# A change to a kernel

A Trainium2 kernel in raw Bass. Each change is traced through the code before it is run; then its result is given, and at the end why.

## The inputs

The reference program's inputs, by name, type and shape:

~~~text
x: float32 [8, 112, 256]
ctx_512: float32 [8, 375, 128]
mask_BxSxS_ik0: int32 [8, 112, 112]
mask_Bx1xS2_if1: int32 [8, 1, 375]
L0_xattn_Wq: float32 [256, 256]
L0_xattn_bq: float32 [256]
L0_xattn_Wk: float32 [128, 256]
L0_xattn_bk: float32 [256]
L0_xattn_Wv: float32 [128, 256]
L0_xattn_bv: float32 [256]
L0_xattn_Wo: float32 [256, 256]
L0_xattn_bo: float32 [256]
L1_xattn_Wq: float32 [256, 256]
L1_xattn_bq: float32 [256]
L1_xattn_Wk: float32 [128, 256]
L1_xattn_bk: float32 [256]
L1_xattn_Wv: float32 [128, 256]
L1_xattn_bv: float32 [256]
L1_xattn_gamma: float32 [256]
L1_xattn_beta: float32 [256]
L2_xattn_Wq: float32 [256, 256]
L2_xattn_bq: float32 [256]
L2_xattn_Wk: float32 [128, 256]
L2_xattn_bk: float32 [256]
L2_xattn_Wv: float32 [128, 256]
L2_xattn_bv: float32 [256]
L2_xattn_Wo: float32 [256, 256]
L2_xattn_bo: float32 [256]
L3_xattn_norm_g: float32 [256]
L3_xattn_norm_b: float32 [256]
L3_xattn_sa_kv: float32 [6, 256, 2048]
L3_xattn_sa_q: float32 [6, 256, 1024]
L3_xattn_sa_ow: float32 [6, 1024, 256]
L3_xattn_sa_ob: float32 [6, 256]
L3_xattn_ca_kv: float32 [6, 128, 2048]
L3_xattn_ca_q: float32 [6, 256, 1024]
L3_xattn_ca_ow: float32 [6, 1024, 256]
L3_xattn_ca_ob: float32 [6, 256]
L3_xattn_ff_w1: float32 [6, 256, 1024]
L3_xattn_ff_b1: float32 [6, 1024]
L3_xattn_ff_w2: float32 [6, 1024, 256]
L3_xattn_ff_b2: float32 [6, 256]
L3_xattn_pre_g: float32 [6, 256]
L3_xattn_pre_b: float32 [6, 256]
~~~

## The kernel

This version passes the check below. Parts that the changes do not touch are left out, as marked.

~~~python
import concourse.bass as bass
from concourse import mybir
from contextlib import ExitStack
def attention_layers(nc, x, ctx_nat, ctx_tr, self_mask, ctx_mask, front, dec, out):
    f32, f32r, i32 = mybir.dt.float32, mybir.dt.float32r, mybir.dt.int32
    ALU, ACT, AX = mybir.AluOpType, mybir.ActivationFunctionType, mybir.AxisListType
    ds = bass.ds
    B, S, E = x.shape
    _, S2, C = ctx_nat.shape
    L, _, HDIM = dec["sa_q"].shape
    P = 128
    EK = E // P
    D = 64
    H = HDIM // D
    HC = HDIM // P
    FC = dec["ff_w1"].shape[2] // P
    NB = 2
    PAIRS = B // NB
    T2 = NB * S
    KJ = 3
    KR = S2 // KJ
    G = 4
    GB = H // G
    SG = NB * GB
    NH = NB * H
    V2 = HDIM // 512
    S2E = S2 + S2 % 2
    FRONT_SCALE = float(E) ** -0.5
    SCALE = float(D) ** -0.5
    MASKED = -1.0e9 / SCALE
    NU = 2
    ROUNDS = PAIRS // NU
    assert B == ROUNDS * NU * NB
# ... lines 34 to 62 stand in the diff
            if self.part == START:
                return ROUNDS * FRONT[name]
            return ROUNDS * FRONT[name] + BETWEEN.get(name, 0) + self.it * MAIN[name]
        def at(self, name, k):
            return self.base(name) + k
        def emptied(self, name, k):
            return self.base(name) + k + 1
        def next(self, name):
            self.n[name] = self.n.get(name, 0) + 1
            return self.n[name] - 1
        def check(self):
# ... lines 74 to 79 stand in the diff
            return scope.enter_context(nc.sbuf_tensor(name, shape, dt))
        def in_one_place(name, name_r, shape, dt=f32, dt_r=f32r):
# ... lines 82 to 84 left out
        def sem(name):
            return scope.enter_context(nc.semaphore(name))
# ... lines 87 to 93 stand in the diff
        ctx_parts = sb("ctx_parts", [P, 2, NB, S2E], f32r)
        w_q = sb("w_q", [P, EK, HDIM])
        w_kv = sb("w_kv", [P, EK, 2 * HDIM])
# ... lines 97 to 101 left out
        f_1 = sb("f_1", [P, EK, FC * P])
        f_2 = sb("f_2", [P, FC, E])
        f_b1 = sb("f_b1", [P, FC])
        norm = sb("norm", [P, 2, EK])
        pre = sb("pre", [P, 2, EK])
        o_bias = sb("o_bias", [S, 3, E])
        tw = sb("tw", [S, NB, E])
        stats = sb("stats", [S, NB, 6])
# ... lines 110 to 114 left out
        tnT = sb("tnT", [P, EK, T2])
        tnT_next = sb("tnT_next", [P, EK, T2])
        kT = sb("kT", [P, HC, T2])
# ... lines 118 to 124 stand in the diff
        tn, tn_next = (qcT[0:S, :, :].rearrange("p h t -> p (h t)")[:, n:n + NB * E].rearrange("p (b e) -> p b e", b=NB)
                       for n in (0, FC * T2))
        cT = qcT
        hT = qcT[:, 0:FC, :]
        prob = sb("prob", [KR, PROBS, G * S])
        probT = sb("probT", [KR, 2, KJ, G * S])
        negmax = sb("negmax", [P, G * SG + NH])
# ... lines 132 to 138 stand in the diff
        fw = [q_flat[:, 0:FW], q_flat[:, FW:2 * FW], oT[:, :, :].rearrange("p c t -> p (c t)")[:, 0:FW]]
        fwq = [a[:, 0:EK * E].rearrange("p (k n) -> p k n", k=EK) for a in fw]
# ... lines 141 to 155 left out
        four = c_q[:, :, :].rearrange("p k n -> p (k n)")
# ... lines 157 to 159 left out
        banks = {n: scope.enter_context(nc.psum_tensor(n, [P, 512], f32))
                 for n in ("proj0", "proj1", "score0", "score1", "tr0", "tr1", "sum0", "sum1")}
        ready = {n: sem(f"{n}_ready") for n in banks}
        taken = {n: sem(f"{n}_taken") for n in banks if "score" not in n}
# ... lines 164 to 171 left out
        smask_used = sem("smask_used")
        cbias_written = sem("cbias_written")
        front_done = sem("front_done")
        loaded = {n: sem(f"{n}_loaded") for n in
                  ("w_q", "w_kv", "w_o", "c_q", "c_kT", "c_v", "c_o", "f_1", "f_2", "small")}
        dve_step = sem("dve_step")
# ... lines 178 to 181 left out
        tn_ready = sem("tn_ready")
        resid_ready = sem("resid_ready")
        negmax_ready = sem("negmax_ready")
        exp_ready = sem("exp_ready")
        rtotal_ready = sem("rtotal_ready")
        prob_ready = sem("prob_ready")
# ... lines 188 to 196 left out
        def _(sp):
# ... lines 198 to 283 left out
                    sp.sem_inc(loaded["w_q"], 16)
                    sp.sem_inc(loaded["w_kv"], 16)
# ... lines 286 to 300 left out
            sp.dma_start(out.rearrange("b s e -> s b e"), t_all[:, :, :]).then_inc(stored, 16)
            sp.wait_ge(stored, 16)
        @block.gpsimd
        def _(pool):
            pool.memset(ident[:, :], 0.0).then_inc(setup_ids, 1)
# ... lines 306 to 312 stand in the diff
            pool.tensor_copy(ctx_parts[:, :, :, S2:S2E], kT[:, 0, 0:2 * NB * (S2E - S2)]
# ... lines 314 to 318 left out
            def inverse_std(at, which, u=0):
                k = at.next("stats")
                pool.wait_ge(stats_ready, at.at("stats", k + 1))
                pool.tensor_tensor(veps[:, u], mv2[:, u, :, 1], eps[:, which, :], ALU.add).then_inc(pool_step, 1)
                pool.wait_ge(pool_step, at.at("pool", at.next("pool") + 1))
                pool.tensor_tensor(rstd2[:, u], veps[:, u], minus_half[:, :], ALU.pow).then_inc(rstd_ready, 1)
            def add_bias(bias, tw=tw):
                pool.tensor_tensor(tw[:, :, :], tw[:, :, :], bias.unsqueeze(1).broadcast_to([S, NB, E]), ALU.add)\
                    .then_inc(resid_ready, 1)
            pool.wait_ge(rows_loaded, 16 * ROW_DMAS)
            with pool.Fori(0, ROUNDS) as i:
                at = Place(FRONT_LOOP, i)
                for u in range(NU):
                    pool.wait_ge(ready["proj0"], at.at("proj0", u + 1))
                    add_bias(fbias[0:S, 0, :], ftw[u])
                for u in range(NU):
                    inverse_std(at, 1, u)
                for u in range(NU):
# ... lines 337 to 352 stand in the diff
                    pool.wait_ge(loaded["small"], (l + 1) * (16 * SMALL))
# ... lines 354 to 381 stand in the diff
            def fill(at, name):
                if name in taken:
                    pe.wait_ge(taken[name], at.emptied(name, at.next(name)))
# ... lines 385 to 511 left out
            def normed(at, n, name, a=tn):
                pe.wait_ge(tn_ready, at.at("tn", NB * (n + 1)))
                transposes_of(at, a, name)
            def projected(at, name, w, m, c):
                project(at, name, [w[:, k, c * P:(c + 1) * P] for k in range(EK)], [m[:, k, :] for k in range(EK)])
            def chunked(at, w, m, chunks):
                for c in chunks:
                    projected(at, f"proj{c % 2}", w, m, c)
            def emptied(at, *names):
                for name in names:
                    pe.wait_ge(taken[name], at.emptied(name, at.n[name]))
            def values(at, banks_of_values):
                for i in banks_of_values:
                    b, n = i // V2, i % V2
                    col = HDIM + n * 512
# ... lines 527 to 540 stand in the diff
                        ins = pe.matmul(banks[f"score{h}"][0:S, n * S:(n + 1) * S], qT[rows, c + n, b * S:(b + 1) * S],
                                        kT[rows, c + n, b * S:(b + 1) * S], start=True, stop=True)
# ... lines 543 to 564 stand in the diff
            emptied(at, "proj0")
            pe.wait_ge(loaded["w_kv"], 16)
            values(at, range(NB * V2))
            pe.wait_ge(loaded["w_q"], 16)
# ... lines 569 to 578 stand in the diff
                    it = l * PAIRS + p
                    next_layer = (it + 1) // PAIRS
# ... lines 581 to 611 stand in the diff
                    for n in range(0, HC + 4, 2):
                        if n < HC:
# ... lines 614 to 629 left out
                    pe.wait_ge(split_ready, it + 1)
                    for t in range(NH + CA_LAG + SUM_LAG):
                        if t < NH:
                            b, h = t // H, t % H
                            if b == 0 and h % 4 < 2:
# ... lines 635 to 648 stand in the diff
                                                   ident[0:S, 0:S])
                            done(ins, f"tr{i % 2}")
                        if 0 <= t - CA_LAG - SUM_LAG < NH and (t - CA_LAG - SUM_LAG) % G == G - 1:
# ... lines 652 to 658 stand in the diff
                    for c in range(HC):
                        if c % 2 == 0:
                            g = SUM_CA + GB + c // 2
                            pe.wait_ge(taken[f"sum{g % 2}"], at.emptied(f"sum{g % 2}", g // 2 + 1))
                        bank = fill(at, f"proj{c % 2}")
                        for n in range(2):
                            h = 2 * c + n
# ... lines 666 to 689 stand in the diff
            def filled(at, name):
                act.wait_ge(ready[name], at.at(name, at.next(name) + 1))
                return banks[name]
            def copy(o, i):
                return act.activation(o, i, ACT.Copy)
            def plus(o, i, bias):
                return act.activation(o, i, ACT.Identity, bias=bias)
            def softmax_row(at, k, o, i, scale, col):
                act.wait_ge(negmax_ready, at.at("negmax", k + 1))
                act.activation(o, i, ACT.Exp, bias=negmax[0:S, col:col + 1], scale=scale,
                               accum_out=total[0:S, col:col + 1]).then_inc(exp_ready, 1)
            act.wait_ge(setup_done, 1)
            with act.Fori(0, ROUNDS) as i:
                at = Place(FRONT_LOOP, i)
                for n in range(3):
# ... lines 705 to 743 left out
                    if n != 1:
                        for u in range(NU):
                            bank = filled(at, "proj0")
                            plus(faT[u][:, 0, :], bank[:, 0:T2], fcol[:, n, 2, 0:1]).then_inc(taken["proj0"], 1)
            def normed(at, o, scale_bias, name):
                bank = filled(at, name)
                for k in range(EK):
# ... lines 751 to 817 stand in the diff
                        act.wait_ge(ready[name], at.at(name, QC[name] + c // 2 + 1))
# ... lines 819 to 829 left out
                    for t in range(NH + CA_LAG + SUM_LAG):
                        if 0 <= t - CA_LAG < NH and (t - CA_LAG) % 2 == 0:
                            i = t - CA_LAG
                            if i % G == 0:
                                g = SUM_CA + i // G
                                act.wait_ge(ready[f"sum{g % 2}"], at.at(f"sum{g % 2}", g // 2))
                            bank = filled(at, "tr0")
# ... lines 837 to 845 stand in the diff
                            bank = filled(at, "sum0")
                            copy(cT[:, h:h + G, b * S:(b + 1) * S], bank[:, 0:G * S].rearrange("p (h s) -> p h s", h=G))\
# ... lines 848 to 863 stand in the diff
            def filled(at, name):
                dve.wait_ge(ready[name], at.at(name, at.next(name) + 1))
                return banks[name]
            def gate(s, value):
                dve.wait_ge(s, value)
                dve.sem_inc(passed, 1)
# ... lines 870 to 872 left out
            def linked(at):
                gate(dve_step, at.at("dve", at.next("dve") + 1))
# ... lines 875 to 950 left out
                        dve.tensor_copy(fcT[u][:, S:T2], bank[:, 0:S]).then_inc(taken["sum1"], 1)
# ... lines 952 to 982 left out
            def normed(at, a, o=tn):
                wait_rstd(at)
                for b in range(NB):
                    normalise(o[:, b, :], a, b).then_inc(tn_ready, 1)
            def chunk(at, o, n):
                bank = filled(at, "proj1")
                dve.tensor_copy(o, bank[0:o.shape[0], 0:n]).then_inc(taken["proj1"], 1)
            def values(at, b):
# ... lines 991 to 1023 stand in the diff
            at = Place(START)
            new_smask(0)
            first = t_all[:, 0:NB, :]
            statistics(at, first)
# ... lines 1028 to 1039 stand in the diff
            at.check()
            with dve.Fori(0, L) as l:
                with dve.Fori(0, PAIRS) as p:
                    it = l * PAIRS + p
                    at = Place(MAIN_LOOP, it)
                    next_tokens = t_all[:, ds((p + 2) % PAIRS * NB, NB), :]
                    def residual(o, with_statistics=True, between=None):
                        dve.wait_ge(resid_ready, at.at("resid", at.next("resid") + 1))
                        for b, name in enumerate(("sum1", "proj1")):
                            if between and b == 1:
                                between()
                            bank = filled(at, name)
                            dve.tensor_tensor(o[:, b, :], bank[0:S, 0:E], tw[:, b, :], ALU.add).then_inc(taken[name], 1)
                            if with_statistics:
                                dve.wait_ge(taken[name], at.emptied(name, at.n[name]))
# ... lines 1055 to 1078 stand in the diff
                    gate(cbias_written, it + 1)
                    residual(tw)
# ... lines 1081 to 1086 stand in the diff
                        columns = slice(first, first + G - 1, 2)
                        dve.wait_ge(high_ready, at.at("high", c + 1))
# ... lines 1089 to 1093 left out
                            dve.tensor_copy(qcaT[:, n, :], bank[:, 0:T2]).then_inc(taken["sum1"], 1)
# ... lines 1095 to 1098 left out
                    for t in range(NH + CA_LAG + SUM_LAG):
                        if t < NH:
# ... lines 1101 to 1115 stand in the diff
                            if i % G == 1:
                                g = SUM_CA + i // G
                                dve.wait_ge(ready[f"sum{g % 2}"], at.at(f"sum{g % 2}", g // 2))
                            bank = filled(at, "tr1")
                            dve.tensor_copy(probT[:, i // G % 2, :, i % G * S:(i % G + 1) * S],
                                            bank[0:KR, 0:KJ * S].rearrange("p (j s) -> p j s", j=KJ)).then_inc(taken["tr1"], 1)
                        if 0 <= t - CA_LAG - SUM_LAG < NH and (t - CA_LAG - SUM_LAG) % (2 * G) == 2 * G - 1:
                            g = (t - CA_LAG - SUM_LAG) // G
                            b, h = g // GB, g % GB * G
# ... lines 1125 to 1157 stand in the diff
_COLUMNS = ("bq", "bk", "bv", "ff_b1", "pre_g", "pre_b", "norm_g", "norm_b")
_FRONT = [["Wq", "bq", "Wk", "bk", "Wv", "bv", "Wo", "bo"], ["Wq", "bq", "Wk", "bk", "Wv", "bv", "gamma", "beta"],
# ... lines 1160 to 1188 left out
~~~

## The check

Each version is built for the chip and then run in the instruction-level simulator with its race detector on. The run must end, and the outputs must be finite and agree with the reference within bounds. A version can fail by a data race, a semaphore race, a deadlock, NaN or inf, wrong values, a read of memory that it has not written, or a refusal by the build. The simulator fills memory that was never written with NaN and refuses most reads of bytes that still belong to an earlier tile.

## Change 1, to the kernel above

~~~diff
--- before.py
+++ after.py
@@ -34,29 +34,34 @@
     FRONT = {"proj0": 14 * NU, "proj1": 14 * NU, "score0": 3 * NU, "score1": 3 * NU, "tr0": 2 * NU, "tr1": 2 * NU,
              "sum0": 3 * NU, "sum1": 3 * NU, "stats": NU, "tn": NU, "resid": 2 * NU, "negmax": 3 * NB * NU,
              "exp": 3 * NB * NU, "prob": 3 * NB * NU, "rtotal": 0, "dve": (4 * NB + 3) * NU, "pool": NU, "high": 0}
+    SELF_MASKED = -1.0e30
     HALF = HC // 2
-    SA_OUT = HALF
-    CA_OUT = 1 + V2 + 3 * HALF
-    Q_END = CA_OUT + 1 + HC // 2
-    FF_OUT = Q_END + FC // 2
+    SA_OUT = 0
+    QC = {"proj0": V2, "proj1": 1 + V2}
+    Q_END = 1 + V2 + HALF + HC
+    CA_OUT = Q_END + HALF
+    FF_OUT = CA_OUT + 1 + FC // 2
     CA_LAG = 4
     SUM_LAG = 2
     PROBS = 6
-    EARLY = SG // 2
     DUOS = SG // 2
-    QC = {"proj0": HALF + V2, "proj1": HALF + 1 + V2}
-    SUM_Q = DUOS + 2
+    KEY_STEPS = {t: c for c, t in enumerate((1, 2, 3, 4, 6, 8, 10, 12))}
+    QUERY_STEPS = {t: c for c, t in enumerate((14, 16, 18, 20, NH + 2, NH + 3, NH + 4, NH + 5))}
+    SUM_Q = 2
     SUM_CA = SUM_Q + HC
-    MAIN = {"proj0": FF_OUT - 2, "proj1": FF_OUT + 1, "score0": (SG + NH) // 2, "score1": (SG + NH) // 2,
-            "tr0": (SG + NH) // 2, "tr1": (SG + NH) // 2, "sum0": DUOS // 2 + HALF + NH // G // 2 + 3,
-            "sum1": DUOS // 2 + HALF + NH // G // 2 + 3,
+    MAIN = {"proj0": V2 + HALF + HC + HALF + 1 + FC // 2 + 1, "proj1": FF_OUT + 1, "score0": (SG + NH) // 2,
+            "score1": (SG + NH) // 2, "tr0": (SG + NH) // 2, "tr1": (SG + NH) // 2,
+            "sum0": 1 + HALF + NH // G // 2 + DUOS // 2, "sum1": 1 + HALF + NH // G // 2 + 1 + DUOS // 2 + 1,
             "stats": 3, "tn": 3 * NB, "resid": 3, "negmax": SG + NH, "exp": SG + NH,
-            "prob": SG + NH, "rtotal": SG + NH, "dve": 3 + 2 * SG, "pool": 4, "high": HC}
-    BETWEEN = {"proj0": 2 + V2 + HC, "proj1": V2 + HC, "stats": 2, "tn": 2 * NB, "dve": 2 + 2 * EARLY, "pool": 2}
+            "prob": SG + NH, "rtotal": SG + NH, "dve": 3, "pool": 4, "high": HC}
+    BETWEEN = {"proj0": 2 + V2 + HC, "proj1": V2 + HC, "score0": SG // 2, "score1": SG // 2, "tr0": SG // 2, "tr1": SG // 2,
+               "sum0": DUOS // 2, "sum1": DUOS // 2, "stats": 2, "tn": 2 * NB, "negmax": SG, "exp": SG, "prob": SG,
+               "rtotal": SG, "dve": 2, "pool": 2}
     FRONT_LOOP, START, MAIN_LOOP = range(3)
     class Place:
         def __init__(self, part, it=0):
             self.part, self.it, self.n = part, it, {}
+            self.self_0 = NH if part == 2 else 0
         def base(self, name):
             if self.part == FRONT_LOOP:
                 return self.it * FRONT[name]
@@ -74,6 +79,8 @@
             want = (FRONT, BETWEEN, MAIN)[self.part]
             for name, n in self.n.items():
                 assert n == want[name], (name, n, want[name])
+    def heads_of(duo):
+        return duo // (DUOS // NB), duo % (DUOS // NB) * G
     scope = ExitStack()
     with scope:
         def sb(name, shape, dt=f32):
@@ -87,7 +94,6 @@
         ident = sb("ident", [P, P])
         eps = sb("eps", [S, 2, NB])
         minus_half = sb("minus_half", [S, NB])
-        masked = sb("masked", [S, 1])
         t_all = sb("t_all", [S, B, E])
         ctxT = sb("ctxT", [P, B * S2])
         ctxN = sb("ctxN", [KR, NB, KJ, C])
@@ -118,7 +124,7 @@
         v_all = sb("v", [P, NB * HDIM])
         v = v_all[0:S, :].rearrange("p (b n) -> p b n", b=NB)
         oT = sb("oT", [P, HC, T2])
-        qT = oT
+        qT = sb("qT", [P, HC, T2])
         qcaT = oT
         qcT, qc_high = in_one_place("qcT", "qc_high", [P, H, T2])
         before_low, qc_low = in_one_place("before_low", "qc_low", [P, H, T2])
@@ -132,7 +138,7 @@
         total = sb("total", [P, G * SG + NH])
         rtotal = sb("rtotal", [P, G * SG + NH])
         smask = sb("smask", [S, NB, S], i32)
-        smask0 = sb("smask0", [S, NB, S], i32)
+        sbias = sb("sbias", [S, NB, S])
         cmask, cbias = in_one_place("cmask", "cbias", [S, NB, S2], i32, f32)
         FW = 2 * EK * E + 2 * E
         q_flat = qcT[:, :, :].rearrange("p h t -> p (h t)")
@@ -306,7 +312,6 @@
             pool.memset(eps[:, 0, :], 1e-5)
             pool.memset(eps[:, 1, :], 1e-6)
             pool.memset(minus_half[:, :], -0.5)
-            pool.memset(masked[:, :], MASKED)
             pool.memset(cbias[:, :, :], 0.0)
             pool.memset(kT[:, 0, :], 0.0).then_inc(setup_ids, 1)
             pool.wait_ge(setup_ids, 2)
@@ -337,16 +342,17 @@
                     pool.wait_ge(ready["proj0"], at.at("proj0", 9 * NU + u + 1))
                     add_bias(fbias[0:S, 1, :], ftw[u])
             def normalise_group(at, g):
-                pr = prob[0:S, g % PROBS, :].rearrange("p (h k) -> p h k", h=G)
-                pool.wait_ge(rtotal_ready, at.at("rtotal", g + 1))
+                k = at.self_0 + g
+                pr = prob[0:S, k % PROBS, :].rearrange("p (h k) -> p h k", h=G)
+                pool.wait_ge(rtotal_ready, at.at("rtotal", k + 1))
                 pool.tensor_tensor(pr, pr, rtotal[0:S, G * g:G * g + G].unsqueeze(2).broadcast_to([S, G, S]), ALU.mult)\
                     .then_inc(prob_ready, 1)
             at = Place(START)
             inverse_std(at, 0)
+            for g in range(SG):
+                normalise_group(at, g)
             inverse_std(at, 0)
             at.check()
-            for g in range(EARLY):
-                normalise_group(Place(MAIN_LOOP), g)
             with pool.Fori(0, L) as l:
                 with pool.Fori(0, PAIRS) as p:
                     at = Place(MAIN_LOOP, l * PAIRS + p)
@@ -354,28 +360,29 @@
                     pool.wait_ge(taken["proj1"], at.emptied("proj1", 0))
                     pool.tensor_tensor(tw[:, :, :], t_all[:, ds(p * NB, NB), :],
                                        o_bias[:, 0, :].unsqueeze(1).broadcast_to([S, NB, E]), ALU.add).then_inc(resid_ready, 1)
-                    for g in range(EARLY, SG):
-                        normalise_group(at, g)
                     whole = ctxT[:, ds(p * (NB * S2), NB * S2)].rearrange("p (b s) -> p b s", b=NB)
                     pool.tensor_copy(ctx_parts[:, 0, :, 0:S2], whole).then_inc(pool_step, 1)
                     pool.wait_ge(pool_step, at.at("pool", at.next("pool") + 1))
                     pool.sem_inc(pool_passed, 1)
                     pool.tensor_tensor(ctx_parts[:, 1, :, 0:S2], whole, ctx_parts[:, 0, :, 0:S2].bitcast(f32), ALU.subtract)\
                         .then_inc(split_ready, 1)
-                    for n in (1, 2):
-                        inverse_std(at, 0)
-                        pool.wait_ge(tn_ready, at.at("tn", NB * n))
-                        add_bias(o_bias[:, n, :])
-                        if n == 1:
-                            for i in range(NH):
-                                row = prob[0:S, i % PROBS, 0:S2]
-                                pool.wait_ge(rtotal_ready, at.at("rtotal", SG + i + 1))
-                                pool.tensor_tensor(row, row, rtotal[0:S, G * SG + i:G * SG + i + 1].broadcast_to([S, S2]),
-                                                   ALU.mult).then_inc(prob_ready, 1)
-                    for g in range(EARLY):
-                        if g == 2:
-                            inverse_std(at, 0)
-                        normalise_group(Place(MAIN_LOOP, l * PAIRS + p + 1), g)
+                    inverse_std(at, 0)
+                    pool.wait_ge(tn_ready, at.at("tn", NB))
+                    add_bias(o_bias[:, 1, :])
+                    for i in range(NH):
+                        row = prob[0:S, i % PROBS, 0:S2]
+                        pool.wait_ge(rtotal_ready, at.at("rtotal", i + 1))
+                        pool.tensor_tensor(row, row, rtotal[0:S, G * SG + i:G * SG + i + 1].broadcast_to([S, S2]),
+                                           ALU.mult).then_inc(prob_ready, 1)
+                    for g in range(4):
+                        normalise_group(at, g)
+                    inverse_std(at, 0)
+                    pool.wait_ge(tn_ready, at.at("tn", 2 * NB))
+                    add_bias(o_bias[:, 2, :])
+                    for g in range(4, 7):
+                        normalise_group(at, g)
+                    inverse_std(at, 0)
+                    normalise_group(at, 7)
                     at.check()
         @block.tensor
         def _(pe):
@@ -527,14 +534,9 @@
                     project(at, f"proj{n % 2}", [tnT_next[:, k, b * S:(b + 1) * S] for k in range(EK)],
                             [w_kv[:, k, col:col + 512] for k in range(EK)])
             OUT_SLOTS = ("sum1", "proj1")
-            def heads_of(duo):
-                return duo // (DUOS // NB), duo % (DUOS // NB) * G
             def self_scores(at, duo):
                 b, c = heads_of(duo)
-                if duo == 0:
-                    pe.wait_ge(negmax_ready, at.base("negmax"))
-                else:
-                    pe.wait_ge(exp_ready, at.at("exp", 2 * duo))
+                pe.wait_ge(negmax_ready, at.at("negmax", at.self_0 + 2 * duo))
                 for n in range(G):
                     for h in range(2):
                         rows = slice(h * D, (h + 1) * D)
@@ -543,22 +545,23 @@
                         if n == G - 1:
                             done(ins, f"score{h}")
             def self_transposes(at, g):
-                pe.wait_ge(prob_ready, at.at("prob", g + 1))
+                k = at.self_0 + g
+                pe.wait_ge(prob_ready, at.at("prob", k + 1))
                 bank = fill(at, f"tr{g % 2}")
                 for h in range(G):
-                    ins = pe.transpose(bank[0:S, h * S:(h + 1) * S], prob[0:S, g % PROBS, h * S:(h + 1) * S],
+                    ins = pe.transpose(bank[0:S, h * S:(h + 1) * S], prob[0:S, k % PROBS, h * S:(h + 1) * S],
                                        ident[0:S, 0:S])
                 done(ins, f"tr{g % 2}")
             def self_sums(at, duo):
                 b, c = heads_of(duo)
                 for h in range(2):
-                    pe.wait_ge(taken[f"tr{h}"], at.emptied(f"tr{h}", duo + 1))
+                    pe.wait_ge(taken[f"tr{h}"], at.emptied(f"tr{h}", at.self_0 // 2 + duo + 1))
                 bank = fill(at, f"sum{duo % 2}")
                 for n in range(G):
                     for h in range(2):
                         col = (2 * (c + n) + h) * D
                         ins = pe.matmul(bank[h * D:(h + 1) * D, n * S:(n + 1) * S], v[:, b, col:col + D],
-                                        probT[0:S, h, 0, n * S:(n + 1) * S], start=True, stop=True)
+                                        probT[0:S, h, duo % 2, n * S:(n + 1) * S], start=True, stop=True)
                 done(ins, f"sum{duo % 2}")
             at = Place(START)
             normed(at, 0, "proj0")
@@ -569,10 +572,23 @@
             chunked(at, w_q, tnT_next, range(HC))
             chunked(at, w_kv, tnT_next, range(HC))
             emptied(at, "proj0", "proj1")
-            for duo in range(EARLY // 2):
-                self_scores(Place(MAIN_LOOP), duo)
+            self_scores(at, 0)
+            self_scores(at, 1)
+            self_transposes(at, 0)
+            self_transposes(at, 1)
+            self_scores(at, 2)
+            self_sums(at, 0)
+            self_transposes(at, 2)
+            self_transposes(at, 3)
+            self_scores(at, 3)
+            self_sums(at, 1)
+            self_transposes(at, 4)
+            self_transposes(at, 5)
+            self_sums(at, 2)
+            self_transposes(at, 6)
+            self_transposes(at, 7)
+            self_sums(at, 3)
             normed(at, 1, "proj0", tn_next)
-            emptied(at, "proj0")
             at.check()
             with pe.Fori(0, L) as l:
                 with pe.Fori(0, PAIRS) as p:
@@ -581,31 +597,16 @@
                     at = Place(MAIN_LOOP, it)
                     def weights(name):
                         pe.wait_ge(loaded[name], (l + 1) * 16)
-                    self_transposes(at, 0)
-                    self_transposes(at, 1)
-                    self_scores(at, 2)
-                    self_sums(at, 0)
-                    self_transposes(at, 2)
-                    self_transposes(at, 3)
+                    pe.wait_ge(taken["proj0"], at.emptied("proj0", 0))
                     pe.wait_ge(loaded["w_kv"], (next_layer + 1) * 16)
-                    chunked(at, w_kv, tnT_next, (0, 1))
-                    self_sums(at, 1)
-                    chunked(at, w_kv, tnT_next, (2, 3))
-                    self_scores(at, 3)
-                    self_transposes(at, 4)
-                    self_transposes(at, 5)
-                    chunked(at, w_kv, tnT_next, (4, 5))
-                    self_sums(at, 2)
-                    chunked(at, w_kv, tnT_next, (6, 7))
-                    self_transposes(at, 6)
-                    self_transposes(at, 7)
-                    self_sums(at, 3)
-                    emptied(at, "sum0", "sum1")
+                    values(at, (0,))
+                    for i in range(2):
+                        pe.wait_ge(taken[f"sum{i}"], at.emptied(f"sum{i}", 0))
                     weights("w_o")
                     out_rows(at, [oT[:, c, :] for c in range(HC)], [w_o[:, c, :] for c in range(HC)], slots=OUT_SLOTS)
-                    values(at, range(NB * V2 - 1))
+                    values(at, (1, 2))
                     normed(at, 0, "sum0")
-                    values(at, range(NB * V2 - 1, NB * V2))
+                    values(at, (3,))
                     weights("c_q")
                     emptied(at, "sum0")
                     weights("c_kT")
@@ -635,14 +636,26 @@
                                 name = f"proj{h % 2}"
                                 pe.wait_ge(taken[name], at.emptied(name, fills[name] - HALF + h // 4 + 1))
                             if t < 2:
-                                pe.wait_ge(exp_ready, at.at("exp", SG))
+                                pe.wait_ge(negmax_ready, at.base("negmax"))
                             else:
-                                pe.wait_ge(negmax_ready, at.at("negmax", SG + t - 1))
+                                pe.wait_ge(negmax_ready, at.at("negmax", t - 1))
                             high, low = (a[:, h, b * S:(b + 1) * S] for a in (qc_high, qc_low))
                             project(at, f"score{t % 2}", [high, high, low], [ctx_parts[:, n, b, :] for n in (0, 1, 0)])
+                        if t in KEY_STEPS:
+                            c = KEY_STEPS[t]
+                            projected(at, f"proj{c % 2}", w_kv, tnT_next, c)
+                        if t == NH + 1:
+                            for i in range(2):
+                                pe.wait_ge(taken[f"proj{i}"], at.emptied(f"proj{i}", at.n[f"proj{i}"]))
+                            self_scores(at, 0)
+                        if t in QUERY_STEPS:
+                            c = QUERY_STEPS[t]
+                            if c == 0:
+                                pe.wait_ge(loaded["w_q"], (next_layer + 1) * 16)
+                            projected(at, f"proj{c % 2}", w_q, tnT_next, c)
                         if 0 <= t - CA_LAG < NH:
                             i = t - CA_LAG
-                            pe.wait_ge(prob_ready, at.at("prob", SG + i + 1))
+                            pe.wait_ge(prob_ready, at.at("prob", i + 1))
                             bank = fill(at, f"tr{i % 2}")
                             for j in range(KJ):
                                 ins = pe.transpose(bank[0:KR, j * S:(j + 1) * S], prob[0:S, i % PROBS, j * KR:(j + 1) * KR],
@@ -652,7 +665,7 @@
                             g = (t - CA_LAG - SUM_LAG) // G
                             b = g // GB
                             for i in range(2):
-                                pe.wait_ge(taken[f"tr{i}"], at.emptied(f"tr{i}", (SG + G * (g + 1)) // 2))
+                                pe.wait_ge(taken[f"tr{i}"], at.emptied(f"tr{i}", G * (g + 1) // 2))
                             project(at, f"sum{g % 2}", [ctxN[:, b, j, :] for j in range(KJ)],
                                     [probT[:, g % 2, j, :] for j in range(KJ)])
                     weights("c_v")
@@ -666,24 +679,34 @@
                             ins = pe.matmul(bank[n * D:(n + 1) * D, 0:T2], c_v[:, h * D:(h + 1) * D], cT[:, h, :],
                                             start=True, stop=True)
                         done(ins, f"proj{c % 2}")
+                    self_scores(at, 1)
                     weights("c_o")
                     out_rows(at, [oT[:, c, :] for c in range(HC)], [c_o[:, c, :] for c in range(HC)], written=True,
                              slots=OUT_SLOTS)
-                    pe.wait_ge(loaded["w_q"], (next_layer + 1) * 16)
-                    chunked(at, w_q, tnT_next, range(HC - 1))
-                    normed(at, 1, "sum0")
-                    chunked(at, w_q, tnT_next, range(HC - 1, HC))
-                    early = Place(MAIN_LOOP, it + 1)
-                    emptied(at, "proj0", "proj1")
-                    self_scores(early, 0)
+                    self_transposes(at, 0)
+                    self_transposes(at, 1)
+                    self_scores(at, 2)
+                    self_sums(at, 0)
+                    normed(at, 1, "proj0")
+                    self_transposes(at, 2)
+                    self_transposes(at, 3)
                     weights("f_1")
-                    emptied(at, "sum0")
-                    chunked(at, f_1, tnT, range(FC))
-                    self_scores(early, 1)
+                    emptied(at, "proj0")
+                    chunked(at, f_1, tnT, (0, 1))
+                    self_sums(at, 1)
+                    chunked(at, f_1, tnT, (2, 3))
+                    self_scores(at, 3)
+                    chunked(at, f_1, tnT, range(4, FC))
                     weights("f_2")
+                    def between():
+                        for g in range(4, 8):
+                            self_transposes(at, g)
+                            if g == 5:
+                                normed(at, 2, "proj0", tn_next)
+                        self_sums(at, 2)
                     out_rows(at, [hT[:, c, :] for c in range(FC)], [f_2[:, c, :] for c in range(FC)], written=True,
-                             slots=OUT_SLOTS, between=lambda: normed(at, 2, "sum0", tn_next))
-                    emptied(at, "sum0")
+                             slots=OUT_SLOTS, between=between)
+                    self_sums(at, 3)
                     at.check()
         @block.scalar
         def _(act):
@@ -751,67 +774,62 @@
                     ins = act.activation(o[:, k, :], bank[:, k * T2:(k + 1) * T2], ACT.Identity,
                                          scale=scale_bias[:, 0, k:k + 1], bias=scale_bias[:, 1, k:k + 1])
                 ins.then_inc(taken[name], 1)
-            def self_exponentials(at, t, heads=range(G)):
-                if t >= PROBS and heads[0] == 0:
-                    act.wait_ge(ready[f"tr{t % 2}"], at.at(f"tr{t % 2}", (t - PROBS) // 2 + 1))
+            def self_exponentials(at, g, heads=range(G)):
+                k = at.self_0 + g
                 if heads[0] == 0:
-                    act.wait_ge(negmax_ready, at.at("negmax", t + 1))
-                bank = banks[f"score{t % 2}"]
+                    act.wait_ge(negmax_ready, at.at("negmax", k + 1))
                 for h in heads:
-                    col = G * t + h
-                    ins = act.activation(prob[0:S, t % PROBS, h * S:(h + 1) * S], bank[0:S, h * S:(h + 1) * S],
-                                         ACT.Exp, bias=negmax[0:S, col:col + 1], scale=SCALE,
+                    col = G * g + h
+                    row = prob[0:S, k % PROBS, h * S:(h + 1) * S]
+                    ins = act.activation(row, row, ACT.Exp, bias=negmax[0:S, col:col + 1], scale=-1.0,
                                          accum_out=total[0:S, col:col + 1])
                 if heads[-1] == G - 1:
                     ins.then_inc(exp_ready, 1)
             def chunk(at, o, n, func=ACT.Copy, **kw):
                 bank = filled(at, "proj0")
                 act.activation(o, bank[0:o.shape[0], 0:n], func, **kw).then_inc(taken["proj0"], 1)
-            def values(at):
-                for b in range(NB):
-                    chunk(at, v[:, b, 0:512], 512)
-            def queries(at):
-                for c in range(0, HC, 2):
-                    chunk(at, qT[:, c, :], T2)
+            def values(at, b):
+                chunk(at, v[:, b, 0:512], 512)
+            def queries(at, c):
+                chunk(at, qT[:, c, :], T2)
             def keys(at, c):
                 chunk(at, kT[:, c, :], T2)
             def self_probabilities(at, g):
                 bank = filled(at, "tr0")
-                copy(probT[0:S, 0, 0, :], bank[0:S, 0:G * S]).then_inc(taken["tr0"], 1)
+                copy(probT[0:S, 0, g // 2 % 2, :], bank[0:S, 0:G * S]).then_inc(taken["tr0"], 1)
             def attended(at, duo):
-                b, c = duo // (DUOS // NB), duo % (DUOS // NB) * G
+                b, c = heads_of(duo)
                 bank = filled(at, "sum0")
                 copy(oT[:, c:c + G, b * S:(b + 1) * S], bank[:, 0:G * S].rearrange("p (n s) -> p n s", n=G))\
                     .then_inc(taken["sum0"], 1)
             at = Place(START)
             act.wait_ge(rows_loaded, 16 * ROW_DMAS)
             normed(at, tnT_next, norm, "proj0")
-            values(at)
-            queries(at)
+            for b in range(NB):
+                values(at, b)
+            for c in range(0, HC, 2):
+                queries(at, c)
             for c in range(0, HC, 2):
                 keys(at, c)
-            for t in range(EARLY):
-                self_exponentials(Place(MAIN_LOOP), t)
+            for g in range(4):
+                self_exponentials(at, g)
+            self_probabilities(at, 0)
+            attended(at, 0)
+            self_probabilities(at, 2)
+            self_exponentials(at, 4)
+            self_exponentials(at, 5)
+            self_probabilities(at, 4)
+            self_exponentials(at, 6)
+            attended(at, 2)
+            self_exponentials(at, 7)
+            self_probabilities(at, 6)
             normed(at, tnT_next, norm, "proj0")
             at.check()
             with act.Fori(0, L) as l:
                 with act.Fori(0, PAIRS) as p:
                     at = Place(MAIN_LOOP, l * PAIRS + p)
-                    self_probabilities(at, 0)
-                    attended(at, 0)
-                    self_probabilities(at, 2)
-                    self_exponentials(at, 4)
-                    keys(at, 0)
-                    self_exponentials(at, 5)
-                    keys(at, 2)
-                    self_probabilities(at, 4)
-                    keys(at, 4)
-                    self_exponentials(at, 6)
-                    attended(at, 2)
-                    keys(at, 6)
-                    self_exponentials(at, 7)
-                    self_probabilities(at, 6)
-                    values(at)
+                    values(at, 0)
+                    values(at, 1)
                     normed(at, tnT, norm, "sum0")
                     def upper_part(c):
                         name = f"proj{c % 2}"
@@ -837,9 +855,12 @@
                             copy(probT[:, i // G % 2, :, i % G * S:(i % G + 1) * S],
                                  bank[0:KR, 0:KJ * S].rearrange("p (j s) -> p j s", j=KJ)).then_inc(taken["tr0"], 1)
                         if t < NH:
-                            k = SG + t
                             row = prob[0:S, t % PROBS, 0:S2]
-                            softmax_row(at, k, row, row, -1.0, G * SG + t)
+                            softmax_row(at, t, row, row, -1.0, G * SG + t)
+                        if KEY_STEPS.get(t, 1) % 2 == 0:
+                            keys(at, KEY_STEPS[t])
+                        if QUERY_STEPS.get(t, 1) % 2 == 0:
+                            queries(at, QUERY_STEPS[t])
                         if 0 <= t - CA_LAG - SUM_LAG < NH and (t - CA_LAG - SUM_LAG) % (2 * G) == G - 1:
                             g = (t - CA_LAG - SUM_LAG) // G
                             b, h = g // GB, g % GB * G
@@ -848,16 +869,27 @@
                                 .then_inc(taken["sum0"], 1)
                     for c in range(0, HC, 2):
                         chunk(at, oT[:, c, :], T2)
-                    queries(at)
+                        self_exponentials(at, c // 4, range(c % 4, c % 4 + 2))
+                    self_exponentials(at, 2)
+                    self_exponentials(at, 3)
+                    self_probabilities(at, 0)
+                    attended(at, 0)
                     act.wait_ge(loaded["small"], (l + 1) * (16 * SMALL))
-                    normed(at, tnT, pre, "sum0")
-                    early = Place(MAIN_LOOP, l * PAIRS + p + 1)
+                    normed(at, tnT, pre, "proj0")
+                    self_probabilities(at, 2)
                     for c in range(0, FC, 2):
+                        if c < FC // 2:
+                            self_exponentials(at, 4, range(c, c + 2))
                         chunk(at, hT[:, c, :], T2, ACT.Relu, bias=f_b1[:, c:c + 1])
-                        self_exponentials(early, c // 4, range(c % 4, c % 4 + 2))
-                    self_exponentials(early, 2)
-                    self_exponentials(early, 3)
-                    normed(at, tnT_next, norm, "sum0")
+                        if c < FC // 2:
+                            self_exponentials(at, 5, range(c, c + 2))
+                        else:
+                            self_exponentials(at, 6, range(c - FC // 2, c - FC // 2 + 2))
+                    self_exponentials(at, 7)
+                    self_probabilities(at, 4)
+                    normed(at, tnT_next, norm, "proj0")
+                    self_probabilities(at, 6)
+                    attended(at, 2)
                     assert at.n["proj0"] == MAIN["proj0"] and at.n["tr0"] == MAIN["tr0"] and at.n["sum0"] == MAIN["sum0"]
         @block.vector
         def _(dve):
@@ -991,33 +1023,35 @@
                 chunk(at, v[:, b, 512:1024], 512)
             def new_smask(it):
                 dve.wait_ge(smask_loaded, (it + 1) * 16)
-                dve.tensor_scalar(smask0[:, :, :], smask[:, :, :], 0.0, None, ALU.is_equal).then_inc(smask_used, 1)
+                dve.tensor_scalar(sbias[:, :, :], smask[:, :, :], 0.0, SELF_MASKED, ALU.is_equal, ALU.mult)\
+                    .then_inc(smask_used, 1)
                 gate(smask_used, it + 1)
-            def self_reciprocals(at, t):
-                cols = slice(G * t, G * t + G)
-                dve.wait_ge(exp_ready, at.at("exp", t + 1))
+            def self_reciprocals(at, g):
+                cols = slice(G * g, G * g + G)
+                dve.wait_ge(exp_ready, at.at("exp", at.self_0 + g + 1))
                 dve.reciprocal(rtotal[0:S, cols], total[0:S, cols]).then_inc(rtotal_ready, 1)
-            def queries(at, chunks):
-                for c in chunks:
-                    chunk(at, qT[:, c, :], T2)
+            def queries(at, c):
+                chunk(at, qT[:, c, :], T2)
             def keys(at, c):
                 chunk(at, kT[:, c, :], T2)
-            def self_maxima(at, t, here):
-                name = f"score{t % 2}"
-                b, cols = t // GB, slice(G * t, G * t + G)
-                gate(ready[name], at.at(name, t // 2 + 1))
-                four = banks[name][0:S, 0:G * S].rearrange("p (h k) -> p h k", h=G)
-                dve.copy_predicated(four, smask0[:, b, :].unsqueeze(1).broadcast_to([S, G, S]),
-                                    masked[:, 0:1].unsqueeze(1).broadcast_to([S, G, S])).then_inc(dve_step, 1)
-                linked(here)
-                dve.reduce_max(rtotal[0:S, cols], four, AX.X).then_inc(dve_step, 1)
-                linked(here)
-                dve.tensor_scalar(negmax[0:S, cols], rtotal[0:S, cols], -SCALE, None, ALU.mult).then_inc(negmax_ready, 1)
+            def self_maxima(at, g):
+                k = at.self_0 + g
+                name = f"score{k % 2}"
+                if k >= PROBS:
+                    gate(ready[f"tr{k % 2}"], at.at(f"tr{k % 2}", (k - PROBS) // 2 + 1))
+                gate(ready[name], at.at(name, k // 2 + 1))
+                for h in range(G):
+                    col = G * g + h
+                    ins = dve.tensor_tensor_reduce(out=prob[0:S, k % PROBS, h * S:(h + 1) * S],
+                                                   in0=banks[name][0:S, h * S:(h + 1) * S], in1=sbias[:, g // GB, :],
+                                                   scale=-SCALE, scalar=3.4e38, op0=ALU.add, op1=ALU.min,
+                                                   accum_out=negmax[0:S, col:col + 1])
+                ins.then_inc(negmax_ready, 1)
             def self_probabilities(at, g):
                 bank = filled(at, "tr1")
-                dve.tensor_copy(probT[0:S, 1, 0, :], bank[0:S, 0:G * S]).then_inc(taken["tr1"], 1)
+                dve.tensor_copy(probT[0:S, 1, g // 2 % 2, :], bank[0:S, 0:G * S]).then_inc(taken["tr1"], 1)
             def attended(at, duo):
-                b, c = duo // (DUOS // NB), duo % (DUOS // NB) * G
+                b, c = heads_of(duo)
                 bank = filled(at, "sum1")
                 dve.tensor_copy(oT[:, c:c + G, b * S:(b + 1) * S], bank[:, 0:G * S].rearrange("p (n s) -> p n s", n=G))\
                     .then_inc(taken["sum1"], 1)
@@ -1028,12 +1062,28 @@
             normed(at, first)
             for b in range(NB):
                 values(at, b)
-            queries(at, range(1, HC, 2))
+            for c in range(1, HC, 2):
+                queries(at, c)
             for c in range(1, HC, 2):
                 keys(at, c)
-            for t in range(EARLY):
-                self_maxima(Place(MAIN_LOOP), t, at)
-                self_reciprocals(Place(MAIN_LOOP), t)
+            for g in range(4):
+                self_maxima(at, g)
+            for g in range(4):
+                self_reciprocals(at, g)
+            self_probabilities(at, 1)
+            self_maxima(at, 4)
+            self_maxima(at, 5)
+            self_probabilities(at, 3)
+            self_reciprocals(at, 4)
+            self_reciprocals(at, 5)
+            self_maxima(at, 6)
+            attended(at, 1)
+            self_maxima(at, 7)
+            self_probabilities(at, 5)
+            self_reciprocals(at, 6)
+            self_reciprocals(at, 7)
+            self_probabilities(at, 7)
+            attended(at, 3)
             second = t_all[:, NB:2 * NB, :]
             statistics(at, second)
             normed(at, second, tn_next)
@@ -1055,24 +1105,6 @@
                                 ins = dve.bn_stats(stats[:, b, :], o[:, b, :])
                         if with_statistics:
                             variances(at, ins)
-                    self_probabilities(at, 1)
-                    self_maxima(at, 4, at)
-                    self_probabilities(at, 3)
-                    self_maxima(at, 5, at)
-                    self_reciprocals(at, 4)
-                    keys(at, 1)
-                    attended(at, 1)
-                    self_reciprocals(at, 5)
-                    keys(at, 3)
-                    self_maxima(at, 6, at)
-                    self_probabilities(at, 5)
-                    self_maxima(at, 7, at)
-                    keys(at, 5)
-                    self_reciprocals(at, 6)
-                    keys(at, 7)
-                    self_reciprocals(at, 7)
-                    self_probabilities(at, 7)
-                    attended(at, 3)
                     dve.wait_ge(cmask_loaded, (it + 1) * 16)
                     dve.tensor_scalar(cbias[:, :, :], cmask[0:S, :, :], 0.0, MASKED, ALU.is_equal, ALU.mult)\
                         .then_inc(cbias_written, 1)
@@ -1081,6 +1113,7 @@
                     values(at, 0)
                     normed(at, tw)
                     values(at, 1)
+                    new_smask(it + 1)
                     def lower_part(c):
                         name = f"proj{c % 2}"
                         first = c // 2 * G + c % 2
@@ -1101,15 +1134,15 @@
                             name = f"score{t % 2}"
                             col = G * SG + t
                             if t >= PROBS:
-                                gate(ready[f"tr{t % 2}"], at.at(f"tr{t % 2}", (SG + t - PROBS) // 2 + 1))
-                            gate(ready[name], at.at(name, (SG + t) // 2 + 1))
+                                gate(ready[f"tr{t % 2}"], at.at(f"tr{t % 2}", (t - PROBS) // 2 + 1))
+                            gate(ready[name], at.at(name, t // 2 + 1))
                             dve.tensor_tensor_reduce(out=prob[0:S, t % PROBS, 0:S2], in0=banks[name][0:S, 0:S2],
                                                      in1=cbias[:, t // H, :], scale=-SCALE, scalar=3.4e38,
                                                      op0=ALU.add, op1=ALU.min, accum_out=negmax[0:S, col:col + 1])\
                                 .then_inc(negmax_ready, 1)
                         if 0 <= t - 1 < NH:
                             col = G * SG + t - 1
-                            dve.wait_ge(exp_ready, at.at("exp", SG + t))
+                            dve.wait_ge(exp_ready, at.at("exp", t))
                             dve.reciprocal(rtotal[0:S, col:col + 1], total[0:S, col:col + 1]).then_inc(rtotal_ready, 1)
                         if 0 <= t - CA_LAG < NH and (t - CA_LAG) % 2 == 1:
                             i = t - CA_LAG
@@ -1125,33 +1158,49 @@
                             bank = filled(at, "sum1")
                             dve.tensor_copy(cT[:, h:h + G, b * S:(b + 1) * S],
                                             bank[:, 0:G * S].rearrange("p (h s) -> p h s", h=G)).then_inc(taken["sum1"], 1)
+                        if KEY_STEPS.get(t, 0) % 2 == 1:
+                            keys(at, KEY_STEPS[t])
+                        if t == NH + 2:
+                            self_maxima(at, 0)
+                        if t == NH + 4:
+                            self_maxima(at, 1)
+                        if QUERY_STEPS.get(t, 0) % 2 == 1:
+                            queries(at, QUERY_STEPS[t])
                     for c in range(1, HC, 2):
                         chunk(at, oT[:, c, :], T2)
-                    residual(tw)
-                    queries(at, (1,))
+                        if c >= HC // 2:
+                            self_reciprocals(at, (c - HC // 2) // 2)
+                    self_maxima(at, 2)
+                    self_maxima(at, 3)
+                    self_reciprocals(at, 2)
+                    residual(tw, between=lambda: self_reciprocals(at, 3))
+                    self_probabilities(at, 1)
                     normed(at, tw)
-                    queries(at, range(3, HC, 2))
-                    new_smask(it + 1)
-                    early = Place(MAIN_LOOP, it + 1)
+                    self_maxima(at, 4)
+                    self_probabilities(at, 3)
+                    self_maxima(at, 5)
                     def hidden(c):
                         bank = filled(at, "proj1")
                         dve.tensor_scalar(hT[:, c, :], bank[:, 0:T2], f_b1[:, c:c + 1], 0.0, ALU.add, ALU.max)\
                             .then_inc(taken["proj1"], 1)
-                    self_maxima(early, 0, at)
                     hidden(1)
-                    self_maxima(early, 1, at)
+                    self_reciprocals(at, 4)
+                    attended(at, 1)
                     hidden(3)
-                    self_reciprocals(early, 0)
+                    self_reciprocals(at, 5)
+                    self_maxima(at, 6)
                     hidden(5)
+                    self_maxima(at, 7)
+                    hidden(7)
+                    self_reciprocals(at, 6)
                     statistics(at, next_tokens)
-                    hidden(7)
-                    self_reciprocals(early, 1)
-                    self_maxima(early, 2, at)
+                    self_reciprocals(at, 7)
                     normed(at, next_tokens, tn_next)
-                    self_maxima(early, 3, at)
-                    self_reciprocals(early, 2)
-                    residual(t_all[:, ds(p * NB, NB), :], False)
-                    self_reciprocals(early, 3)
+                    def probabilities_of_last():
+                        self_probabilities(at, 5)
+                        self_probabilities(at, 7)
+                    residual(t_all[:, ds(p * NB, NB), :], False, between=probabilities_of_last)
+                    attended(at, 3)
                     assert all(at.n[k] == MAIN[k] for k in ("proj1", "tr1", "sum1", "dve", "stats", "resid"))
 _DECODER = ["sa_kv", "sa_q", "sa_ow", "sa_ob", "ca_kv", "ca_q", "ca_ow", "ca_ob", "ff_w1", "ff_b1", "ff_w2", "ff_b2",
             "pre_g", "pre_b", "norm_g", "norm_b"]
~~~

### Trace

1. Hunks in order.
- Constants: new QC, Q_END, CA_OUT, FF_OUT, SUM_Q, KEY_STEPS, QUERY_STEPS, MAIN, BETWEEN; `self_0` is NH in the main loop, else 0.
- `heads_of` made global. `masked` and its memset removed. `qT` gets its own tensor. `smask0` (i32) becomes `sbias` (f32).
- Pool: `normalise_group` uses k = self_0+g; all eight groups run at START; main loop reordered.
- PE: `self_scores` waits on `negmax_ready` only; `probT` slot `duo % 2`; whole self attention at START; key and query projections move into the cross loop; last two `normed` use proj0.
- ACT: exponentials in place on `prob`; matching reorder.
- DVE: `self_maxima` is a `tensor_tensor_reduce` from the score bank into `prob`; `new_smask` moved; matching reorder.

2. Sizes. ACT runs `self_exponentials(at, c // 4, ...)` over `range(0, HC, 2)` and the key chunks run to c=7, so HC=8, H=16, GB=4, SG=8, NH=32, V2=2, DUOS=4, HALF=4; `hidden(7)` gives FC=8. SUM_CA=10.

3. Main counts.
- proj0 on PE: values 0 and 2 (2), HALF from the left-out loop, keys 4, queries 4, c_v 4, normed 1, f_1 4, normed 1 = 24. MAIN: 2+4+8+4+1+4+1 = 24.
- proj1: out_rows 1, values 2, HALF 4, keys and queries 8, c_v 4, out 1, f_1 4, out 1 = 25 = FF_OUT+1, with Q_END=15, CA_OUT=19, FF_OUT=24.
- sum0: normed 1, 4, cross 4, duos 0 and 2 = 11 = 1+4+4+2. sum1: 1+4+4+1+2+1 = 13, as MAIN.
- negmax, exp, rtotal, prob: 40 each; tr and score 20. "dve" 3: no `linked` remains in `self_maxima`. BETWEEN adds the 8 groups of START; proj0 2+2+8 = 12. All agree. The uses of SA_OUT, CA_OUT, Q_END, FF_OUT stand in left-out lines.

4. Can PE overwrite a score bank still being read? In START and the main loop only DVE reads it now. Duo d waits `negmax` ≥ self_0+2d, so groups 2d-2 and 2d-1 are reduced; duo 0 waits for all 32 cross rows. Cross t<2 waits `at.base("negmax")`, covering group 7 of the previous trip; t≥2 waits t-1, that is row t-2, same bank. Closed.

5. `prob` slots. Self groups k=32..39 use slots 2,3,4,5,0,1,2,3. The write is gated by `ready[tr]` ≥ (k-6)//2+1: k=32 needs fill 14 of tr0, the transpose of row 26, slot 2. Correct; k=39 needs tr1 fill 17, group 1 (k=33, slot 3). Cross rows t=0..5 of the next trip have no such gate. They follow `ready[score]`, incremented by a matmul issued after all transposes of the previous trip. The Trainium skill, page "TensorE: Matmul & The Clock Gate", states that matmuls start and end in program order and that a transpose is a matmul, so the old reads are finished. At START, k=6 and 7 gate on fill 1 of tr0 and tr1.

6. In-place Exp on ACT. It waits `negmax_ready` ≥ k+1, incremented by the last of four reduces. The values stored are -SCALE·(score+bias), the accumulator is their minimum, and Exp with scale -1.0 and that bias gives exp(s - max). A masked element is 1.25e29, finite, and its exponential is 0. The reduce has one PSUM input and one SBUF input, legal for VectorE. `total` column reuse is ordered: ACT of the next trip follows `negmax_ready`, which DVE raises after the earlier reciprocals and several gates.

7. `probT` writes. `self_probabilities(g)` writes [h, duo%2]. Duo 2 overwrites the slot of duo 0: transposes 4 and 5 are issued after `self_sums(at, 0)`, and the copy waits `ready[tr]`. Duo 3 (transposes 6, 7) overwrites slot 1, read by `self_sums(at, 1)`, issued earlier in both START and the main loop. Duo 1 against the cross sums: transposes come after them on PE. The next trip's cross copies wait `ready[sum]` ≥ g//2 = 5 for g=10, after `self_sums(at, 3)`. No overlap.

8. `oT` now takes the next pair's self output while also holding the c_v result. `attended(0)` follows `self_sums(at, 0)`, issued after the c_o `out_rows`, so PE has read oT. The earlier writes of oT columns c=1,3 by DVE are covered by PE's wait inside `out_rows(written=True)`, whose body is left out. At the next trip PE waits `taken[sum0]` and `taken[sum1]` ≥ emptied(0) before the w_o `out_rows`; these cover `attended(2)` and `attended(3)`. `qcaT` writes follow later sum fills.

9. Who writes `qT` before `self_scores(at, 0)`? At t=33 PE waits both proj banks emptied. Written by then: keys 0..7 and queries 0..3 (t=14..20). Duo 0 reads b=0, c=0..3: written. Queries 4..7 follow at t=34..37 into other chunks. Duo 1 reads c=4..7 after the c_v loop; `fill` of proj0 for c=0 and proj1 for c=1 waits each bank emptied of its last use, queries 6 and 7. That orders it.

10. `kT`, `qT`, `v` overwrites. Keys at t=1 follow all score matmuls of the previous trip on PE. `values(at, (0,))` follows `self_sums(at, 3)`, so the copy into `v` is after its reads. It reads `tnT_next` after `taken["proj0"]` ≥ emptied(0), ACT's last `normed`. That `normed` overwrites `tnT_next` after all projections. `tn_next` lies in qcT at column FC·T2 onward; its write keeps its place after `hidden(7)`.

11. `sbias`. `new_smask(it + 1)` follows group 7 of the previous trip by several gates on DVE and is followed by `gate(smask_used, ...)` before group 0. The SP side that raises `smask_loaded` is left out.

12. Deadlock, tail of the trip. PE `self_transposes(0)` needs Pool group 0, needing DVE reciprocals 0 inside the chunk loop, needing ACT exponentials 0 after chunks c=0,2: free. DVE maxima 2,3 need `self_scores(at, 1)` and transposes 28, 29: done. Residual then takes sum1. `self_scores(2)` needs negmax 36: done. `self_sums(0)` needs DVE `self_probabilities(1)`, after the residual, whose `between` needs ACT exponentials 3: free. Pool `inverse_std` follows group 3. `self_sums(1)` fills sum1 after f_1 chunks 0,1; DVE `attended(1)` follows `hidden(1)` and reciprocals 4, which ACT reaches at c=2 before chunk 2. `self_scores(3)` needs maxima 5: done. Maxima 6 needs transpose 0. In `between`, transpose 5 needs tr1 emptied of group 3: done. `normed(2)` needs `tn_next`, needing Pool groups 4..6 then `inverse_std`: reciprocals 6 precede `statistics`. Transpose 7 needs probabilities 5, reached after the b=0 residual on sum1, filled before `between` if it sits between the two rows, as DVE's does. No cycle.

13. Cross loop. At t=34 DVE maxima 0 needs `self_scores(0)` at PE t=33, needing negmax 32 (DVE t=31) and proj1 emptied (t=20). Fill orders of proj0 and proj1 match on ACT and DVE. Free.

14. Space. `qT` adds 8·T2·4 bytes per partition; `sbias` equals `smask0`. The total cannot be formed from the printed lines.

15. No printed line shows a fault. The riskiest new access is the read of `qT` chunks 4..7 in `self_scores(at, 1)`, closed by `pe.wait_ge(taken[name], at.emptied(name, at.next(name)))` in `fill`. Remaining risk lies in left-out weight reload waits and SBUF space. The forecast is a pass.

Verdict before the run: it passes the check (chance of passing: 66 in 100).

### Result

The version passed the check. It also gave the right result on a Trainium2 chip.

## Why change 1 passed

A near version failed with a data race:

~~~text
RaceCondition: Single-core race (core 0)
WRITE(probT) without proper synchronization with prior op READ(probT) which is PE instruction #1021, but this WRITE is only synchronized with PE instructions through #1016.
Prior Instruction I-2377 :  PE Matmult wait:S[sum0_taken]>=R[PE_tmp_2374] out=[dt.float32@sum0_set:[[512, 64], [1, 112]]] in=[dt.float32@probT_set:[[2688, 112], [1, 112]], dt.float32@v_set+1024:[[2048, 112], [1, 64]]] start_tensor_calc=True stop_tensor_calc=True tile_size=(128, 64) tile_position=(0, 0) 
[cut]
~~~

From that version to this one:

~~~diff
--- before.py
+++ after.py
@@ -562,5 +562,5 @@
                         col = (2 * (c + n) + h) * D
                         ins = pe.matmul(bank[h * D:(h + 1) * D, n * S:(n + 1) * S], v[:, b, col:col + D],
-                                        probT[0:S, h, 0, n * S:(n + 1) * S], start=True, stop=True)
+                                        probT[0:S, h, duo % 2, n * S:(n + 1) * S], start=True, stop=True)
                 done(ins, f"sum{duo % 2}")
             at = Place(START)
@@ -797,5 +797,5 @@
             def self_probabilities(at, g):
                 bank = filled(at, "tr0")
-                copy(probT[0:S, 0, 0, :], bank[0:S, 0:G * S]).then_inc(taken["tr0"], 1)
+                copy(probT[0:S, 0, g // 2 % 2, :], bank[0:S, 0:G * S]).then_inc(taken["tr0"], 1)
             def attended(at, duo):
                 b, c = heads_of(duo)
@@ -1050,5 +1050,5 @@
             def self_probabilities(at, g):
                 bank = filled(at, "tr1")
-                dve.tensor_copy(probT[0:S, 1, 0, :], bank[0:S, 0:G * S]).then_inc(taken["tr1"], 1)
+                dve.tensor_copy(probT[0:S, 1, g // 2 % 2, :], bank[0:S, 0:G * S]).then_inc(taken["tr1"], 1)
             def attended(at, duo):
                 b, c = heads_of(duo)
~~~

The weakest place is `probT` at the end of a trip. In `between()` PE issues the transposes of groups 4 to 7 and only then `self_sums(at, 2)`. The copy of group 6 waits only on `ready["tr0"]`. Engines are ordered only by semaphores, and matmuls end in program order (the Trainium skill, "TensorE: Matmul & The Clock Gate"), so that wait covers PE work up to the transpose and nothing later. With `duo % 2` and `g // 2 % 2`, duo 3 writes slot 1, last read by `self_sums(at, 1)`, issued earlier, while duo 2 reads slot 0.

The near version used slot 0 throughout. Its message shows a matmul into `sum0_set` reading `probT_set` at offset 0 and `v_set+1024`: b=1, h=0, which is duo 2. The writer is cut; it is likely ACT's `self_probabilities(at, 6)`. The gap from #1016 to #1021 fits the four transposes of group 7.

The kernel before the change also used slot 0, safely, because `self_sums(at, 2)` came before `self_transposes(at, 6)`. The near version on a chip: not run.

The trace in hindsight. Step 7 decided it: it paired each `probT` slot with its last reader and found that reader issued before the transpose. It did not say that transposes 6 and 7 now precede `self_sums(at, 2)`, which is why two slots are needed, and step 15 ranked the `qT` read above this access. Steps 3, 8, 11 and 12 rested on left-out lines: the HALF loop, the uses of CA_OUT and FF_OUT, `out_rows`, the SP side of `smask_loaded`, the place of `between`. Step 14 left space open. The pass and the chip run settle the space, weight reload and deadlock doubts.

To carry over. When PE work is reordered around a staging buffer that another engine fills from PSUM, check for each copy that the last matmul reading its slot is issued before the instruction whose semaphore the copy waits on. Where that matmul comes later, the copy must write a different slot or wait for it.
